# A change to a kernel

A Trainium2 kernel in raw Bass. Each change is traced through the code before it is run; then its result is given, and at the end why.

## The inputs

From the reference program:

~~~python
kernel_name = 'mk_audio_tower_d4_tok_audfeat256_r4_b3e719'
~~~

The reference program's inputs, by name, type and shape:

~~~text
x: float32 [16, 250, 64]
L0_tok_W_qry: float32 [64, 64]
L0_tok_W_key: float32 [64, 64]
L0_tok_v: float32 [64]
L0_tok_b: float32 [64]
L0_attn_Wq: float32 [64, 64]
L0_attn_bq: float32 [64]
L0_attn_Wk: float32 [64, 64]
L0_attn_bk: float32 [64]
L0_attn_Wv: float32 [64, 64]
L0_attn_bv: float32 [64]
L0_ffn_attention_mask: float32 [8, 1, 1, 1024]
L0_ffn_wr: float32 [64, 1]
L0_ffn_br: float32 [1]
L0_ffn_w1: float32 [64, 256]
L0_ffn_b1: float32 [256]
L0_ffn_w2: float32 [256, 64]
L0_ffn_b2: float32 [64]
L1_attn_Wqkv: float32 [192, 64]
L1_attn_bqkv: float32 [192]
L1_attn_Wproj: float32 [64, 64]
L1_attn_bproj: float32 [64]
L1_attn_temperature: float32 [1, 8, 1, 1]
L1_ffn_Wr: float32 [64, 64]
L1_ffn_br: float32 [64]
L1_ffn_W1: float32 [64, 64, 128]
L1_ffn_b1: float32 [64, 128]
L1_ffn_W2: float32 [64, 128, 64]
L1_ffn_b2: float32 [64, 64]
L2_attn_W_Q: float32 [64, 64]
L2_attn_W_K: float32 [64, 64]
L2_attn_W_V: float32 [64, 64]
L2_ffn_Wr: float32 [64, 8]
L2_ffn_br: float32 [8]
L2_ffn_W1: float32 [8, 64, 64]
L2_ffn_b1: float32 [8, 64]
L2_ffn_g1: float32 [8, 64]
L2_ffn_be1: float32 [8, 64]
L2_ffn_m1: float32 [8, 64]
L2_ffn_v1: float32 [8, 64]
L2_ffn_W2: float32 [8, 64, 64]
L2_ffn_b2: float32 [8, 64]
L2_ffn_g2: float32 [8, 64]
L2_ffn_be2: float32 [8, 64]
L2_ffn_m2: float32 [8, 64]
L2_ffn_v2: float32 [8, 64]
L2_ffn_Wo: float32 [8, 64, 64]
L2_ffn_bo: float32 [8, 64]
L3_attn_ln_gamma: float32 [64]
L3_attn_ln_beta: float32 [64]
L3_attn_Wq: float32 [64, 64]
L3_attn_bq: float32 [64]
L3_attn_Wk: float32 [64, 64]
L3_attn_bk: float32 [64]
L3_attn_Wv: float32 [64, 64]
L3_attn_bv: float32 [64]
L3_attn_Wpos: float32 [64, 64]
L3_attn_bpos: float32 [64]
L3_attn_Wo: float32 [64, 64]
L3_attn_bo: float32 [64]
L3_attn_u_bias: float32 [1, 4, 1, 16]
L3_attn_v_bias: float32 [1, 4, 1, 16]
L3_ffn_W1: float32 [64, 256]
L3_ffn_b1: float32 [256]
L3_ffn_Wg: float32 [256, 8]
L3_ffn_bg: float32 [8]
L3_ffn_Wd: float32 [8, 256, 64]
L3_ffn_bd: float32 [8, 64]
~~~

## The kernel

This version passes the check below. Parts that the changes do not touch are left out, as marked.

~~~python
from contextlib import ExitStack
import numpy as np
import concourse.bass as bass
from concourse import mybir
F32 = mybir.dt.float32
I32 = mybir.dt.int32
U32 = mybir.dt.uint32
BF16 = mybir.dt.bfloat16
ALU = mybir.AluOpType
ACT = mybir.ActivationFunctionType
AX = mybir.AxisListType
SEQS, FRAMES, FEAT, WINDOW = 16, 250, 64, 9
POS = FRAMES - WINDOW + 1
PAIRS = SEQS // 2
COLS = PAIRS * POS
TILE = POS // 2
TILES = 2 * PAIRS
CHUNK = 4 * TILE
CHUNKS = COLS // CHUNK
# ... lines 20 to 22 left out
def chunk(c):
    return slice(c * CHUNK, (c + 1) * CHUNK)
def tile(j):
    return slice(j * TILE, (j + 1) * TILE)
class Stage:
# ... lines 28 to 38 left out
    def sb(self, name, shape, dt=F32):
        return self.ctx.enter_context(self.nc.sbuf_tensor(f"{self.name}_{name}", shape, dt))
    def sem(self, name):
        self.sems.append(self.nc.alloc_semaphore(f"{self.name}_{name}"))
        return self.sems[-1]
# ... lines 44 to 52 left out
        for name, (group, r, at, k) in where.items():
# ... lines 54 to 65 left out
def layer_norm(nc, name, h, x, w, ps, group=None):
# ... lines 67 to 122 left out
def window_attention(nc, x_dram, h, w, ps):
    with Stage(nc, "win") as s:
# ... lines 125 to 131 left out
        total = s.sb("total", [TILE, TILES * 2])
# ... lines 133 to 136 left out
        sum_ready, hidden_ready, scores_ready, scores_kept = s.sem("sum_ready"), s.sem("hidden_ready"), s.sem("scores_ready"), s.sem("scores_kept")
        turned, top_ready, less_top, exp_ready = s.sem("turned"), s.sem("top_ready"), s.sem("less_top"), s.sem("exp_ready")
# ... lines 139 to 142 left out
        with nc.Block() as block:
# ... lines 144 to 170 left out
                    mm = pe.transpose(ps[4][0:TILE, 18 * j:18 * j + 18], scores[:, tile(j)], w["ident"][0:18, 0:18])
# ... lines 172 to 174 left out
                    mm = pe.transpose(ps[j // 4][0:18, tile(j % 4)], token[:, 2 * j:2 * j + 2, :], w["ident"][0:TILE, 0:TILE])
# ... lines 176 to 187 left out
            def _(act):
# ... lines 189 to 198 left out
                for c in range(CHUNKS):
                    act.wait_ge(scores_ready, c + 1)
                    act.activation(scores[:, chunk(c)], ps[c][32 * c:32 * c + 18, :CHUNK], ACT.Copy).then_inc(scores_kept, 1)
# ... lines 202 to 204 left out
                for c in range(CHUNKS):
                    act.wait_ge(rows_turned, c + 1)
                    act.activation(weight_rows[0:18, chunk(c)], ps[c][0:18, :CHUNK], ACT.Copy).then_inc(rows_kept, 1)
            @block.vector
            def _(dve):
# ... lines 210 to 214 left out
                for o in range(WINDOW):
                    dve.tensor_tensor(hidden[:, o], query[:], key[:, :, o:o + POS], ALU.add).then_inc(sum_ready, 1)
                dve.wait_ge(turned, 1)
                got = ps[4][0:TILE, 0:18 * TILES].rearrange("p (a o) -> p a o", o=WINDOW)
                dve.tensor_reduce(top[:], got, AX.X, ALU.max).then_inc(top_ready, 1)
                dve.wait_ge(top_ready, 1)
                dve.tensor_tensor(token[:], got, top[:].unsqueeze(2).to_broadcast([TILE, 2 * TILES, WINDOW]), ALU.subtract).then_inc(less_top, 1)
                dve.wait_ge(exp_ready, 1)
                dve.tensor_reduce(total[:], token[:], AX.X, ALU.add).then_inc(total_ready, 1)
                dve.wait_ge(total_ready, 1)
                dve.reciprocal(top[:], total[:]).then_inc(inverse_ready, 1)
# ... lines 226 to 252 left out
def batch_axis_attention(nc, h, x, w, ps):
    blocks, hd = 8, 8
    with Stage(nc, "mix") as s:
# ... lines 256 to 260 left out
        total = s.sb("total", [TILE, 2 * blocks])
        inverse = s.sb("inverse", [TILE, 2 * blocks])
# ... lines 263 to 266 left out
        qkv_ready, qkv_kept = s.sem("qkv_ready"), s.sem("qkv_kept")
        q_top, q_less, q_exp, q_total, q_inverse, q_scaled = (
            s.sem(n) for n in ("q_top", "q_less", "q_exp", "q_total", "q_inverse", "q_scaled"))
        key_entry_ready, key_entry_kept, value_entry_ready, value_entry_kept = (
            s.sem(n) for n in ("key_entry_ready", "key_entry_kept", "value_entry_ready", "value_entry_kept"))
        key_top_ready, key_exp, key_inverse_ready, key_scaled = (
            s.sem(n) for n in ("key_top_ready", "key_exp", "key_inverse_ready", "key_scaled"))
        value_row_ready, value_row_kept, key_row_ready, key_row_kept = (
            s.sem(n) for n in ("value_row_ready", "value_row_kept", "key_row_ready", "key_row_kept"))
        q_entry_ready, q_entry_kept, context_ready, context_kept = (
            s.sem(n) for n in ("q_entry_ready", "q_entry_kept", "context_ready", "context_kept"))
        mixed_ready, mixed_kept, back_ready, h_ready = (s.sem(n) for n in ("mixed_ready", "mixed_kept", "back_ready", "h_ready"))
# ... lines 279 to 281 left out
        with nc.Block() as block:
            @block.tensor
            def _(pe):
# ... lines 285 to 288 left out
                def turn(name, first, ready):
                    for b in range(4):
                        for k in range(4):
                            src = pos_major[name][:, b // 2, 4 * (b % 2) + k].rearrange("p r j -> p (r j)")
                            mm = pe.transpose(ps[first + b][:, tile(k)], src, w["ident"][0:TILE, 0:TILE])
                        mm.then_inc(ready, 1)
# ... lines 295 to 297 left out
                            mm = pe.transpose(ps[first + b][0:TILE, 128 * k:128 * k + 128], entry_major[name][:, tile(4 * b + k)], w["ident"])
# ... lines 299 to 328 left out
                for j in range(TILES):
                    src = mixed[:, j % 2, 2 * (j // 2):2 * (j // 2) + 2].rearrange("p r h j -> p (r h j)")
                    mm = pe.transpose(ps[j // 4][:, tile(j % 4)], src, w["ident"][0:TILE, 0:TILE])
                    if j % 4 == 3:
                        mm.then_inc(back_ready, 1)
            @block.scalar
            def _(act):
                for b in range(4):
                    act.wait_ge(key_entry_ready, b + 1)
                    act.activation(entries("key", b), ps[b][:, :CHUNK].rearrange("p (k c) -> p k c", k=4), ACT.Copy).then_inc(key_entry_kept, 1)
# ... lines 339 to 345 left out
                for b in range(4):
                    act.wait_ge(key_row_ready, b + 1)
                    act.activation(row_major["key"][:, 4 * b:4 * b + 4, :], ps[b][0:TILE, :].rearrange("p (k e) -> p k e", k=4), ACT.Copy).then_inc(key_row_kept, 1)
                for b in range(4):
                    act.wait_ge(q_entry_ready, b + 1)
                    act.activation(entries("query", b), ps[4 + b][:, :CHUNK].rearrange("p (k c) -> p k c", k=4), ACT.Copy).then_inc(q_entry_kept, 1)
                for n in range(2):
                    act.wait_ge(context_ready, n + 1)
                    act.activation(context[:, 4 * n:4 * n + 4, :], ps[n][:].rearrange("p (a n) -> p a n", a=4), ACT.Copy).then_inc(context_kept, 1)
            @block.vector
            def _(dve):
                for j in range(TILES):
                    dve.wait_ge(qkv_ready, j + 1)
                    for i, n in enumerate(("query", "key", "value")):
                        got = ps[j % 8][0:TILE, 128 * i:128 * i + 128].rearrange("p (a h j) -> p h a j", a=2, h=blocks)
                        bias = w["mix_qkvb"][0:TILE, 64 * i:64 * i + 64].rearrange("p (h j) -> p h j", h=blocks).unsqueeze(2).to_broadcast([TILE, blocks, 2, hd])
                        dve.tensor_tensor(pos_major[n][:, j % 2, :, 2 * (j // 2):2 * (j // 2) + 2], got, bias, ALU.add).then_inc(qkv_kept, 1)
# ... lines 363 to 369 left out
                for b in range(4):
                    dve.wait_ge(value_entry_ready, b + 1)
                    dve.tensor_copy(entries("value", b), ps[4 + b][:, :CHUNK].rearrange("p (k c) -> p k c", k=4)).then_inc(value_entry_kept, 1)
                dve.wait_ge(q_exp, 1)
                dve.tensor_reduce(total[:], wide, AX.X, ALU.add).then_inc(q_total, 1)
                dve.wait_ge(q_total, 1)
                dve.reciprocal(inverse[:], total[:]).then_inc(q_inverse, 1)
                dve.wait_ge(q_inverse, 1)
                dve.tensor_scalar(top[:], inverse[:], float(SEQS * hd) ** 0.5, None, ALU.mult).then_inc(q_inverse, 1)
                dve.wait_ge(key_exp, blocks)
                dve.reciprocal(key_inverse[:], key_total[:]).then_inc(key_inverse_ready, 1)
# ... lines 381 to 386 left out
                for b in range(4):
                    dve.wait_ge(value_row_ready, b + 1)
                    dve.tensor_copy(row_major["value"][:, 4 * b:4 * b + 4, :], ps[4 + b][0:TILE, :].rearrange("p (k e) -> p k e", k=4)).then_inc(value_row_kept, 1)
                for t in range(2):
                    for n in range(2):
                        dve.wait_ge(mixed_ready, 2 * t + n + 1)
                        dst = mixed[:, t, :, 4 * n:4 * n + 4].rearrange("p r h j -> p h r j")
                        dve.tensor_copy(dst, ps[4 + 2 * t + n][0:TILE, :].rearrange("p (h r j) -> p h r j", h=4, r=SEQS)).then_inc(mixed_kept, 1)
                for c in range(CHUNKS):
                    dve.wait_ge(back_ready, c + 1)
                    dve.tensor_tensor(h[:, chunk(c)], h[:, chunk(c)], ps[c][:, :CHUNK], ALU.add).then_inc(h_ready, 1)
                dve.wait_ge(h_ready, CHUNKS)
def top_half_ffn(nc, h, x, w, ps):
    kept_tokens = max(1, int(0.5 * POS)) - 1
    with Stage(nc, "cap") as s:
# ... lines 402 to 410 left out
        score_ready, score_kept, score_spread = s.sem("score_ready"), s.sem("score_kept"), s.sem("score_spread")
        counted, rank_ready, gate_ready = s.sem("counted"), s.sem("rank_ready"), s.sem("gate_ready")
        gate_spread, gate_kept = s.sem("gate_spread"), s.sem("gate_kept")
        up_ready, up_kept, down_ready = s.sem("up_ready"), s.sem("up_kept"), s.sem("down_ready")
        gated, h_plus_x, h_ready = s.sem("gated"), s.sem("h_plus_x"), s.sem("h_ready")
        with nc.Block() as block:
            @block.tensor
            def _(pe):
# ... lines 419 to 422 left out
                for b in range(8):
                    for k in range(4):
                        j = 4 * (b % 4) + k
                        mm = pe.transpose(ps[b][0:TILE, tile(k)], score[:, j, b // 4].unsqueeze(1).to_broadcast([TILE, TILE]), w["ident"][0:TILE, 0:TILE])
# ... lines 427 to 435 left out
                for c in range(CHUNKS):
                    for k in range(4):
                        mm = pe.transpose(ps[c][:, tile(k)], gate_wide[:, 4 * c + k].rearrange("p a f -> p (a f)"), w["ident"][0:TILE, 0:TILE])
# ... lines 439 to 447 left out
            def _(act):
# ... lines 449 to 452 left out
                for c in range(CHUNKS):
                    act.wait_ge(gate_spread, c + 1)
                    act.activation(gate_f[:, chunk(c)], ps[c][:, :CHUNK], ACT.Copy).then_inc(gate_kept, 1)
            @block.vector
            def _(dve):
# ... lines 458 to 483 left out
                for c in range(CHUNKS):
                    dve.wait_ge(gated, c + 1)
                    dve.tensor_tensor(h[:, chunk(c)], h[:, chunk(c)], out[:, chunk(c)], ALU.add).then_inc(h_ready, 1)
                dve.wait_ge(h_ready, CHUNKS)
            @block.gpsimd
            def _(pool):
                pool.tensor_tensor(h[:], h[:], x[:], ALU.add).then_inc(h_plus_x, 1)
def taylor_attention(nc, h, x, w, ps):
    heads, hd, feats, group = 8, 8, 45, 8
    eps = 1e-12
    scale = float(hd) ** 0.25
    seqs = 2 * TILES
    with Stage(nc, "tay") as s:
# ... lines 497 to 518 stand in the diff
            flat = phi.rearrange("p a h f -> p (a h) f")
            at = 0
            for i in range(hd):
                k = hd - i
                last = eng.tensor_tensor(flat[:, :, at:at + k], flat[:, :, 36 + i:37 + i].to_broadcast([TILE, n * heads, k]),
                                         flat[:, :, 36 + i:44], ALU.mult)
                at += k
                last.then_inc(done, 1)
        with nc.Block() as block:
            @block.tensor
            def _(pe):
                for j in range(TILES):
# ... lines 531 to 585 stand in the diff
                act.activation(squares, qkv[:, 0:2].rearrange("p i j a f -> p i (j a) f"), ACT.Square).then_inc(squared, 1)
                act.wait_ge(norm2_ready, 1)
                act.activation(norm[:, 0], norm2[:, 0], ACT.Sqrt, scale=scale * scale).then_inc(norm_ready, 1)
# ... lines 589 to 602 stand in the diff
                    dve.wait_ge(qkv_ready, j + 1)
                    dve.tensor_tensor(qkv[:, :, j].rearrange("p i a f -> p i (a f)"), ps[j % 8][0:TILE, 0:384].rearrange("p (i f) -> p i f", i=3),
                                      w["tay_qkvb"][0:TILE, :].rearrange("p (i f) -> p i f", i=3), ALU.add).then_inc(qkv_kept, 1)
                dve.wait_ge(squared, 1)
                dve.tensor_reduce(norm2[:].rearrange("p i a h -> p (i a h)"), squares.rearrange("p i a (h e) -> p (i a h) e", e=hd), AX.X, ALU.add).then_inc(norm2_ready, 1)
                dve.wait_ge(norm_ready, 2)
                dve.tensor_scalar(norm[:], norm[:], eps, None, ALU.max).then_inc(norm_safe, 1)
                dve.wait_ge(norm_safe, 1)
                dve.reciprocal(norm2[:], norm[:]).then_inc(norm_inverse, 1)
                dve.wait_ge(norm_inverse, 1)
                dve.tensor_scalar(factor[:, 1], norm2[:, 1], scale, None, ALU.mult).then_inc(factor_ready, 1)
                dve.scalar_tensor_tensor(factor[:, 0], norm2[:, 0], scale * scale, w["tay_temp"][0:TILE, :].unsqueeze(1).to_broadcast([TILE, seqs, heads]),
                                         ALU.mult, ALU.mult).then_inc(factor_ready, 1)
                dve.wait_ge(factor_ready, 2)
# ... lines 617 to 647 stand in the diff
                    lo = group * n
                    pool.tensor_tensor(phi_q[:, n % 2, :, :, 36:44], vectors(0, lo, group),
                                       factor[:, 0, lo:lo + group].unsqueeze(3).to_broadcast([TILE, group, heads, hd]), ALU.mult).then_inc(query_unit, 1)
                    pool.wait_ge(query_unit, n + 1)
                    products(pool, phi_q[:, n % 2], group, query_products)
def expert_routing(nc, x, w, ps, r):
    cols = 2 * TILES
    tokens = r["tokens"]
    with Stage(nc, "route") as s:
        token_major = s.sb("token_major", [TILE, cols, FEAT])
        logits = s.sb("logits", [TILE, cols, EXPERTS])
        best = s.sb("best", [TILE, cols, 8])
        best_at = s.sb("best_at", [TILE, cols, 8], U32)
# ... lines 661 to 666 left out
        before = s.sb("before", [TILE, EXPERTS, cols], BF16)
        keep = s.sb("keep", [TILE, EXPERTS, cols], BF16)
        earlier = s.sb("earlier", [TILE, TILE], BF16)
# ... lines 670 to 681 left out
        split = s.sb("split", [TILE, 2, cols * 2])
# ... lines 683 to 687 left out
        (logits_ready, logits_kept, token_ready, token_kept, best_ready, index_ready, chosen_ready, gap_ready, ratio_ready,
         gates_ready, hot_ready, picked_ready, consts_ready, running_ready, before_ready, counts_ready, count_steps, prefix_ready,
         places_ready, product_ready, slot_ready, split_ready, hot_tiles, source_ready, low_kept, expert_turned, expert_kept,
         combine_ready, combine_turned, combine_kept, stored) = (s.sem(n) for n in (
# ... lines 692 to 694 left out
             "combine_ready combine_turned combine_kept stored").split())
        with nc.Block() as block:
            @block.tensor
            def _(pe):
# ... lines 699 to 702 left out
                for j in range(TILES):
                    mm = pe.transpose(ps[4 + j // 4][0:TILE, 128 * (j % 4):128 * (j % 4) + 128], x[:, tile(j)], w["ident"])
# ... lines 705 to 715 left out
                pe.transpose(ps[4][0:1, 128:256], expert_col[:], w["ident"]).then_inc(expert_turned, 1)
# ... lines 717 to 726 left out
                    mm = pe.transpose(ps[j // 4][:, tile(j % 4)], combine[:, 2 * j:2 * j + 2].rearrange("p a e -> p (a e)"), w["ident"][0:TILE, 0:TILE])
# ... lines 728 to 730 left out
            def _(act):
                act.activation(earlier[:], w["moe_tri"][0:TILE, :], ACT.Copy).then_inc(consts_ready, 1)
                act.activation(ones[:], w["moe_ones"][0:TILE, :], ACT.Copy).then_inc(consts_ready, 1)
                for b in range(4):
                    act.wait_ge(token_ready, b + 1)
                    act.activation(token_major[:, 8 * b:8 * b + 8].rearrange("p a f -> p (a f)"), ps[4 + b][0:TILE, :], ACT.Copy).then_inc(token_kept, 1)
# ... lines 737 to 739 left out
                act.activation(r["expert"][:], ps[4][0:1, 128:256], ACT.Copy).then_inc(expert_kept, 1)
                act.wait_ge(source_ready, 4)
                act.activation(low_digit[:], ps[6][:, 0:128], ACT.Copy).then_inc(low_kept, 1)
                for c in range(CHUNKS):
                    act.wait_ge(combine_turned, c + 1)
                    act.activation(r["combine_t"][:, chunk(c)], ps[c][:, :CHUNK], ACT.Copy).then_inc(combine_kept, 1)
            @block.vector
            def _(dve):
# ... lines 748 to 767 left out
                dve.reciprocal(r["gates"][:, 0], denominator[:]).then_inc(gates_ready, 1)
# ... lines 769 to 810 left out
                dve.tensor_copy(split[:], split_i[:]).then_inc(split_ready, 1)
                dve.wait_ge(split_ready, 3)
                iota = w["iota"][0:TILE, :].unsqueeze(1).to_broadcast([TILE, cols, 128])
                for half in range(2):
# ... lines 815 to 817 left out
                    dve.tensor_tensor(lane_hot, iota, split[:, 0, mine].unsqueeze(2).to_broadcast([TILE, cols, 128]), ALU.is_equal).then_inc(hot_tiles, 1)
                    dve.tensor_tensor(tile_hot, iota, split[:, 1, mine].unsqueeze(2).to_broadcast([TILE, cols, 128]), ALU.is_equal).then_inc(hot_tiles, 1)
# ... lines 820 to 842 left out
def expert_tables(nc, w, ps, r, experts_in):
    ring, group = 8, 4
    rounds = TABLE_TILES // ring
    with Stage(nc, "table") as s:
# ... lines 847 to 852 left out
        rows_here = s.sem("rows_here")
        rows_turned, rows_kept, hidden_ready, hidden_kept, hidden_turned, hidden_t_kept, out_ready, out_kept, ones_ready = (
            s.sem(n) for n in "rows_turned rows_kept hidden_ready hidden_kept hidden_turned hidden_t_kept out_ready out_kept ones_ready".split())
        stored = [s.sem(f"stored{g}") for g in range(2)]
        w1, w2 = r["w1"], r["w2"]
        table = r["table"].rearrange("(t l) f -> l t f", l=128)
        with nc.Block() as block:
# ... lines 860 to 867 left out
            def _(pe):
# ... lines 869 to 894 left out
                def second_product(i, step):
                    registers, expert = experts_of(i, step)
                    for g in range(2):
# ... lines 898 to 901 left out
                        mm.then_inc(out_ready, 1)
# ... lines 903 to 910 left out
                pe.wait_ge(ones_ready, 1)
# ... lines 912 to 920 left out
            def _(dve):
                dve.memset(rows_t[FEAT:FEAT + 1], 1.0).then_inc(ones_ready, 1)
# ... lines 923 to 936 left out
            def _(act):
# ... lines 938 to 941 left out
                def keep_out(i):
                    for g in range(2):
                        act.wait_ge(out_ready, i * 2 + (g + 1))
# ... lines 945 to 962 left out
def expert_sum(nc, h, w, ps, r):
    cols = 2 * TILES
    with Stage(nc, "sum") as s:
        rows_in = s.sb("rows_in", [TILE, cols, 2, FEAT])
        total = s.sb("total", [TILE, cols, FEAT])
        gathered = [s.pool_dma_sem(f"gathered{c}") for c in range(CHUNKS)]
        scaled, total_ready, out_ready, h_ready = s.sem("scaled"), s.sem("total_ready"), s.sem("out_ready"), s.sem("h_ready")
# ... lines 970 to 997 left out
                        mm = pe.matmul(ps[c][:, tile(k)], total[:, 2 * j:2 * j + 2].rearrange("p a f -> p (a f)"), w["ident"][0:TILE, 0:TILE],
                                       start=False, stop=(k == 3), skip_group_check=True)
# ... lines 1000 to 1019 left out
def retention(nc, h, x, w, ps):
    wide = POS + TILE
    with Stage(nc, "ret") as s:
        query = s.sb("query", [128, COLS])
        key = s.sb("key", [128, COLS])
        turned = s.sb("turned", [128, 2, COLS])
        value = s.sb("value", [TILE, TILES, 128])
        kept = s.sb("kept", [TILE, 4, wide])
        (q_ready, q_scaled, rotated, value_ready, value_kept, score_ready, score_kept, out_ready, h_ready) = (
            s.sem(n) for n in "q_ready q_scaled rotated value_ready value_kept score_ready score_kept out_ready h_ready".split())
        with nc.Block() as block:
            @block.tensor
            def _(pe):
# ... lines 1033 to 1045 left out
                def scores(q):
# ... lines 1047 to 1050 left out
                    at = POS * p
                    pe.matmul(ps[4 + q % 4][0:TILE, 0:POS], key[half, tile(2 * p)], query[half, at:at + POS], start=True, stop=True)
                    pe.matmul(ps[4 + q % 4][0:TILE, POS:wide], key[half, tile(2 * p + 1)], query[half, at + TILE:at + POS], start=True, stop=True).then_inc(score_ready, 1)
                def outputs(q):
                    p, a = q // 2, q % 2
                    pe.wait_ge(score_kept, q + 1)
                    dst = ps[p // 2][64 * a:64 * a + 64, POS * (p % 2):POS * (p % 2) + POS]
                    pe.matmul(dst, value[:, 2 * p, 64 * a:64 * a + 64], kept[:, q % 4, 0:POS], start=True, stop=False)
                    pe.matmul(dst[:, TILE:], value[:, 2 * p + 1, 64 * a:64 * a + 64], kept[:, q % 4, POS:wide], start=False, stop=True).then_inc(out_ready, 1)
# ... lines 1060 to 1096 left out
def soft_mixture(nc, h, x, w, ps):
    experts = 8
    with Stage(nc, "mixture") as s:
# ... lines 1100 to 1103 left out
        total = s.sb("total", [TILE, 2])
        inverse = s.sb("inverse", [TILE, 2])
# ... lines 1106 to 1117 left out
        def norm(name, layer):
            at = experts * (2 * "g b m v e".split().index(name) + layer)
# ... lines 1120 to 1130 left out
                        mm = pe.transpose(ps[4 + b][:, tile(k)], gate[:, k % 2, 2 * b + k // 2].unsqueeze(1).to_broadcast([TILE, 128]), w["ident"][0:TILE, 0:TILE])
                    mm.then_inc(gate_spread, 1)
                for t in range(2):
                    mm = pe.transpose(ps[1][0:experts, tile(t)], gate[:, t], w["ident"][0:TILE, 0:TILE])
# ... lines 1135 to 1230 left out
def relative_attention(nc, h, x, w, ps):
    heads, hd, reach, near = 4, 16, 30, TILE + 29
    first_near = [0, POS - near]
    with Stage(nc, "rel") as s:
# ... lines 1235 to 1238 left out
        value = s.sb("value", [TILE, TILES, 2 * heads, 2 * hd])
# ... lines 1240 to 1251 left out
        total = s.sb("total", [TILE, 3, heads])
        inverse = s.sb("inverse", [TILE, 3, heads])
# ... lines 1254 to 1263 left out
        with nc.Block() as block:
# ... lines 1265 to 1339 left out
            def _(pool):
# ... lines 1341 to 1343 left out
                for n in range(heads * CHUNKS):
                    hh, c = n // CHUNKS, n % CHUNKS
                    pool.wait_ge(turn_scaled, 2 * n + 2)
                    pool.tensor_tensor(turn_a[:, hh, chunk(c)], turn_a[:, hh, chunk(c)], turn_b[:, n % 2], ALU.add).then_inc(turned, 1)
# ... lines 1348 to 1350 left out
        with nc.Block() as block:
            @block.tensor
            def _(pe):
# ... lines 1354 to 1372 left out
                            mm = pe.transpose(ps[4 + b][0:TILE, tile(k)], scores[:, u % 3, 2 * b + k // 2, tile(k % 2)], w["ident"][0:TILE, 0:TILE])
# ... lines 1374 to 1392 left out
                for c in range(CHUNKS):
                    for a in range(2):
                        mm = pe.matmul(ps[c][64 * a:64 * a + 64, :CHUNK], w["rel_o"], mixed[:, a, chunk(c)], start=True, stop=True, tile_position=(0, 64 * a))
                    mm.then_inc(out_ready, 1)
            @block.scalar
            def _(act):
                def exps(u):
# ... lines 1400 to 1402 left out
                    for hh in range(heads):
                        row = scores[:, u % 3, hh]
                        act.activation(row, row, ACT.Exp, bias=top[:, u % 3, hh:hh + 1], accum_out=total[:, u % 3, hh:hh + 1]).then_inc(exp_ready, 1)
                def keep_probs(u):
                    for b in range(2):
# ... lines 1408 to 1410 left out
                        act.activation(probs_t[:, u % 2, b], ps[4 + b][0:TILE, :CHUNK], ACT.Copy).then_inc(prob_kept, 1)
                def keep_mixed(u):
                    p, a, t = unit[u]
                    act.wait_ge(mixed_ready, u + 1)
                    act.activation(mixed[:, a, tile(2 * p + t)], ps[6 + u % 2][:, 0:TILE], ACT.Copy).then_inc(mixed_kept, 1)
# ... lines 1416 to 1423 left out
            def _(dve):
                def keep_scores(u):
                    p, a, t = unit[u]
                    j, at = 2 * p + t, first_near[t]
# ... lines 1428 to 1451 left out
                def invert(u):
# ... lines 1453 to 1455 left out
                    dve.reciprocal(inverse[:, u % 3], total[:, u % 3]).then_inc(inverse_ready, 1)
# ... lines 1457 to 1463 left out
                for c in range(CHUNKS):
                    dve.wait_ge(out_ready, c + 1)
                    dve.scalar_tensor_tensor(h[:, chunk(c)], ps[c][:, :CHUNK], w["rel_ob"], h[:, chunk(c)], ALU.add, ALU.add).then_inc(h_ready, 1)
                dve.wait_ge(h_ready, CHUNKS)
            @block.gpsimd
            def _(pool):
                for u in range(units):
                    pool.wait_ge(inverse_ready, u + 1)
                    pool.tensor_tensor(scores[:, u % 3], scores[:, u % 3], inverse[:, u % 3].unsqueeze(2).to_broadcast([TILE, heads, POS]), ALU.mult).then_inc(prob_ready, 1)
def best_expert_ffn(nc, h, x, w, ps, out_dram):
    experts, blocks = 8, 2
    cols = 2 * TILES
    with Stage(nc, "top1") as s:
# ... lines 1477 to 1480 left out
        total = s.sb("total", [TILE, cols])
        inverse = s.sb("inverse", [TILE, cols])
# ... lines 1483 to 1486 left out
        (up_ready, up_kept, logits_ready, steps, exp_ready, gate_turned, gate_kept, y_ready, y_scaled, rest_ready, y_summed,
         final_ready, stored) = (s.sem(n) for n in (
             "up_ready up_kept logits_ready steps exp_ready gate_turned gate_kept y_ready y_scaled rest_ready y_summed final_ready stored").split())
        with nc.Block() as block:
            @block.tensor
            def _(pe):
# ... lines 1493 to 1503 left out
                def experts_of(n):
                    if n >= 4:
                        pe.wait_ge(y_scaled, n - 3)
                    for m in range(blocks):
                        mm = pe.matmul(ps[4 + n % 4][0:TILE, :], hidden[:, m, n % 2, tile(n // 2)], w["top_d"][:, 512 * m:512 * m + 512], start=(m == 0), stop=(m == 1))
                    mm.then_inc(y_ready, 1)
# ... lines 1510 to 1516 left out
                        mm = pe.transpose(ps[b % 4][0:experts, tile(k)], prob[:, 4 * b + k], w["ident"][0:TILE, 0:TILE])
                    mm.then_inc(gate_turned, 1)
                pe.wait_ge(gate_kept, 8)
                for n in range(cols):
# ... lines 1521 to 1524 left out
                    pe.matmul(ps[n % 4][0:TILE, 0:FEAT], h[:, tile(n // 2)], w["ident"][:, 64 * (n % 2):64 * (n % 2) + 64], start=False, stop=True).then_inc(rest_ready, 1)
            @block.scalar
            def _(act):
# ... lines 1528 to 1533 left out
                for b in range(8):
                    act.wait_ge(gate_turned, b + 1)
                    act.activation(gate_t[:, 4 * b:4 * b + 4], ps[b % 4][0:experts, :CHUNK].rearrange("p (k n) -> p k n", k=4), ACT.Copy).then_inc(gate_kept, 1)
            @block.vector
            def _(dve):
# ... lines 1539 to 1546 left out
                dve.tensor_reduce(total[:], prob[:], AX.X, ALU.add).then_inc(steps, 1)
                dve.wait_ge(steps, 4)
                dve.reciprocal(inverse[:], total[:]).then_inc(steps, 1)
                dve.wait_ge(steps, 5)
                dve.tensor_tensor(prob[:], prob[:], inverse[:].unsqueeze(2).to_broadcast(wide), ALU.mult).then_inc(steps, 1)
# ... lines 1552 to 1564 left out
                for n in range(cols):
                    dve.wait_ge(y_ready, n + 1)
                    if n >= 4:
                        dve.wait_ge(y_summed, n - 3)
                    dve.tensor_tensor(scaled[:, n % 4], ps[4 + n % 4][0:TILE, :].rearrange("p (e f) -> p e f", e=experts),
                                      prob[:, n].unsqueeze(2).to_broadcast([TILE, experts, FEAT]), ALU.mult).then_inc(y_scaled, 1)
                    dve.wait_ge(y_scaled, n + 1)
# ... lines 1572 to 1578 left out
            def _(sp):
                for p in range(PAIRS):
# ... lines 1581 to 1587 left out
def diagonal(a):
    k, n = a.shape
    out = np.zeros((2 * k, 2 * n), a.dtype)
    out[:k, :n] = a
    out[k:, n:] = a
    return out
def column(v):
    return both(v.reshape(-1, 1))
def rows(v, n=128):
    return np.broadcast_to(v.reshape(1, -1), (n, v.size))
def parts(i):
    f = np.float32
    out = []
    def add(group, name, a):
        out.append((group, name, np.ascontiguousarray(a, dtype=f)))
    half = np.arange(128) // 64
    add(0, "ident", np.eye(128, dtype=f))
    add(1, "win_q", diagonal(i["L0_tok_W_qry"]))
    add(1, "win_k", diagonal(i["L0_tok_W_key"]))
    add(1, "win_b", column(i["L0_tok_b"]))
    v = np.zeros((128, WINDOW, 18), f)
# ... lines 1609 to 1611 left out
    add(1, "win_v", v.reshape(128, -1))
    sel = np.zeros((128, WINDOW, 128), f)
# ... lines 1614 to 1616 left out
    add(1, "win_out", sel.reshape(128, -1))
    add(0, "mean", (half[:, None] == half[None, :]) / 64.0)
    var = np.zeros((128, TILES, 32), f)
    outm = np.zeros((128, TILES, 128), f)
# ... lines 1621 to 1624 left out
    add(0, "var_rows", var.reshape(128, -1))
    add(0, "rows_out", outm.reshape(128, -1))
    add(0, "ln_eps", np.full((128, 1), LN_EPS))
    add(2, "mix_qkv", np.concatenate([diagonal(i[f"L0_attn_W{n}"].T) for n in "qkv"], 1))
    add(2, "mix_qkvb", rows(np.concatenate([i[f"L0_attn_b{n}"] for n in "qkv"])))
    add(2, "cap_r", diagonal(i["L0_ffn_wr"]))
    add(2, "cap_br", rows(i["L0_ffn_br"]))
    add(2, "cap_1", diagonal(i["L0_ffn_w1"]))
    add(2, "cap_b1", i["L0_ffn_b1"].reshape(2, 128).T)
    w2 = np.zeros((128, 2, 2, 2, 64), f)
    for a in range(2):
        w2[:, a, :, a, :] = i["L0_ffn_w2"].reshape(2, 128, 64).transpose(1, 0, 2)
    add(2, "cap_2", w2.reshape(128, -1))
    add(2, "cap_b2", column(i["L0_ffn_b2"]))
    n = np.arange(POS)
    add(2, "cap_earlier", np.concatenate([n[None, :] < (t * TILE + np.arange(TILE))[:, None] for t in range(2)], 1))
    add(3, "tay_qkv", np.concatenate([diagonal(i["L1_attn_Wqkv"][64 * n:64 * n + 64].T) for n in range(3)], 1))
    add(3, "tay_qkvb", rows(np.concatenate([np.concatenate([i["L1_attn_bqkv"][64 * n:64 * n + 64]] * 2) for n in range(3)])))
    add(3, "tay_temp", rows(i["L1_attn_temperature"]))
    coef = []
# ... lines 1645 to 1655 stand in the diff
    add(4, "moe_b2", diagonal(i["L1_ffn_b2"]))
    n = np.arange(TILE)
    add(4, "moe_tri", n[:, None] < n[None, :])
    add(4, "moe_ones", np.ones((128, 128)))
    add(0, "iota", rows(np.arange(128)))
    add(0, "iota_p", np.arange(128).reshape(-1, 1))
    add(4, "moe_high", (n // 2).reshape(-1, 1))
    add(4, "moe_low", (n % 2)[:, None] * 32 + np.repeat(np.arange(32), 2)[None, :])
    swap = np.arange(64) ^ 1
    add(5, "ret_q", diagonal(i["L2_attn_W_Q"]))
    add(5, "ret_qs", diagonal(i["L2_attn_W_Q"][:, swap]))
    add(5, "ret_k", diagonal(i["L2_attn_W_K"]))
    add(5, "ret_ks", diagonal(i["L2_attn_W_K"][:, swap]))
    add(5, "ret_v", diagonal(i["L2_attn_W_V"]))
# ... lines 1670 to 1673 left out
    sign = np.tile(np.array([-1, 1], f), 32)[:, None]
# ... lines 1675 to 1684 left out
    for n, name in ((1, "W1"), (2, "W2"), (3, "Wo")):
        add(6, f"soft_{n}", np.concatenate([diagonal(a) for a in i["L2_ffn_" + name]], 1))
    add(6, "bn", np.concatenate([both(i[f"L2_ffn_{n}{layer}"].T) for n in ("g", "b", "m", "v", "be") for layer in (1, 2)], 1))
# ... lines 1688 to 1690 left out
    for n in "qkv":
        add(7, "rel_" + n, diagonal(i[f"L3_attn_W{n}"].T))
    wo = np.zeros((4, 32, 64), f)
    wo[:, :16] = i["L3_attn_Wo"].T.reshape(4, 16, 64)
    add(7, "rel_o", wo.reshape(128, 64))
    u, v = (np.ascontiguousarray(i[f"L3_attn_{n}_bias"]).reshape(64) for n in "uv")
# ... lines 1697 to 1702 left out
    add(7, "rel_pos_t", np.concatenate([wpos.T] * 2, 1))
    omega = np.exp(np.arange(0, 64, 2) * (-np.log(10000.0) / 64))
    ends = np.zeros((64, 2))
# ... lines 1706 to 1710 left out
    h8 = np.zeros((128, 8))
# ... lines 1712 to 1714 left out
    add(7, "rel_pos", np.concatenate([diagonal(a) for a in cut], 1))
    add(7, "rel_pos_s", np.concatenate([diagonal(a[:, swap]) for a in cut], 1))
# ... lines 1717 to 1734 left out
def pack(i):
    where, blocks, at, groups = {}, [], 0, {}
    for group, name, a in sorted(parts(i), key=lambda p: p[0]):
# ... lines 1738 to 1744 left out
    return np.concatenate(blocks, 1), where, [groups[g] for g in sorted(groups)]
# ... lines 1746 to 1755 left out
        ps = [ctx.enter_context(nc.psum_tensor(f"bank{b}", [128, 512], F32)) for b in range(8)]
# ... lines 1757 to 1791 left out
~~~

## The check

Each version is built for the chip and then run in the instruction-level simulator with its race detector on. The run must end, and the outputs must be finite and agree with the reference within bounds. A version can fail by a data race, a semaphore race, a deadlock, NaN or inf, wrong values, a read of memory that it has not written, or a refusal by the build. The simulator fills memory that was never written with NaN and refuses most reads of bytes that still belong to an earlier tile.

## Change 1, to the kernel above

~~~diff
--- before.py
+++ after.py
@@ -497,22 +497,24 @@
         qkv = s.sb("qkv", [TILE, 3, TILES, 2, FEAT])
         phi_k = s.sb("phi_k", [TILE, seqs, heads, feats])
         phi_q = s.sb("phi_q", [TILE, 2, group, heads, feats])
-        value = s.sb("value", [TILE, seqs, heads, hd + 1])
+        value_wide = s.sb("value", [TILE, seqs * heads * (hd + 1) + 14])
+        value = value_wide[:, 0:seqs * heads * (hd + 1)].rearrange("p (a h e) -> p a h e", a=seqs, h=heads)
         norm2 = s.sb("norm2", [TILE, 2, seqs, heads])
         norm = s.sb("norm", [TILE, 2, seqs, heads])
         factor = s.sb("factor", [TILE, 2, seqs, heads])
-        kv = s.sb("kv", [90, SEQS, 4, 18])
+        kv_turned = s.sb("kv_turned", [128, SEQS, 90])
+        kv = s.sb("kv", [90, SEQS, 128])
         phi_t = s.sb("phi_t", [90, 4, 4, TILE])
-        inverse = s.sb("inverse", [TILE, 2, 4 * heads])
-        y = s.sb("y", [TILE, TILES, 2, heads, hd])
-        y_f = s.sb("y_f", [128, COLS])
+        inverse = s.sb("inverse", [128, 2, CHUNK])
+        y = s.sb("y", [128, 2, CHUNK])
+        y_scaled = s.sb("y_scaled", [128, 2, CHUNK])
         squares = phi_k[:].rearrange("p a h f -> p (a h f)")[:, 0:2 * seqs * FEAT].rearrange("p (i a f) -> p i a f", i=2, a=seqs)
         (qkv_ready, qkv_kept, squared, norm2_ready, norm_ready, norm_safe, norm_inverse, factor_ready, value_ready, ones_ready,
-         key_unit, query_unit, key_products, query_products, kv_ready, kv_kept, turned, turned_kept, y_ready, y_inverse, y_kept,
-         back_ready, back_kept, out_ready, h_ready) = (s.sem(n) for n in (
+         key_unit, query_unit, key_products, query_products, kv_ready, kv_kept, kv_back, kv_masked, turned, turned_kept, y_ready,
+         y_kept, sum_ready, y_inverse, y_done, out_ready, h_ready) = (s.sem(n) for n in (
              "qkv_ready qkv_kept squared norm2_ready norm_ready norm_safe norm_inverse factor_ready value_ready ones_ready "
-             "key_unit query_unit key_products query_products kv_ready kv_kept turned turned_kept y_ready y_inverse y_kept "
-             "back_ready back_kept out_ready h_ready").split())
+             "key_unit query_unit key_products query_products kv_ready kv_kept kv_back kv_masked turned turned_kept y_ready "
+             "y_kept sum_ready y_inverse y_done out_ready h_ready").split())
         def vectors(i, lo, n):
             return qkv[:, i].rearrange("p j a (h e) -> p (j a) h e", h=heads)[:, lo:lo + n]
         def products(eng, phi, n, done):
@@ -531,55 +533,67 @@
                     if j >= 8:
                         pe.wait_ge(qkv_kept, j - 7)
                     pe.matmul(ps[j % 8][0:TILE, 0:384], x[:, tile(j)], w["tay_qkv"], start=True, stop=True).then_inc(qkv_ready, 1)
-                pe.wait_ge(key_products, hd)
-                pe.wait_ge(ones_ready, 4)
+                pe.wait_ge(ones_ready, 5)
                 pe.wait_ge(value_ready, 1)
                 pe.wait_ge(qkv_kept, TILES)
                 for n in range(4):
+                    pe.wait_ge(key_products, hd * (n // 2 + 1))
                     for k in range(4):
                         p, a = 2 * n + k // 2, k % 2
-                        for g in range(4):
-                            for t in range(2):
-                                col = 2 * (2 * p + t) + a
-                                mm = pe.matmul(ps[n][0:90, 72 * k + 18 * g:72 * k + 18 * g + 18],
-                                               phi_k[:, col, 2 * g:2 * g + 2].rearrange("p h f -> p (h f)"),
-                                               value[:, col, 2 * g:2 * g + 2].rearrange("p h f -> p (h f)"), start=(t == 0), stop=(t == 1))
+                        for t in range(2):
+                            col = 2 * (2 * p + t) + a
+                            for g in range(4):
+                                at = 72 * col + 18 * g
+                                mm = pe.matmul(ps[n][32 * g:32 * g + 32, 90 * k:90 * k + 90], value_wide[:, at:at + 32],
+                                               phi_k[:, col, 2 * g:2 * g + 2].rearrange("p h f -> p (h f)"), start=(t == 0), stop=(t == 1), tile_position=(0, 32 * g))
                     mm.then_inc(kv_ready, 1)
-                def outputs(col):
-                    p, k = col // 4, col % 4
-                    pe.wait_ge(turned_kept, col + 1)
-                    if k == 0:
-                        pe.wait_ge(kv_kept, p // 2 + 1)
-                        if p == 0:
-                            pe.wait_ge(kv_kept, 4)
-                        if p >= 4:
-                            pe.wait_ge(y_kept, p - 3)
-                    for g in range(4):
-                        mm = pe.matmul(ps[p % 4][0:TILE, 72 * k + 18 * g:72 * k + 18 * g + 18], phi_t[:, col % 4, g, :],
-                                       kv[:, 2 * p + col % 2, g, :], start=True, stop=True)
-                    mm.then_inc(y_ready, 1)
-                for col in range(seqs):
+                for n in range(4):
+                    pe.wait_ge(kv_kept, n + 1)
+                    for k in range(4):
+                        mm = pe.transpose(ps[4 + n][0:90, 128 * k:128 * k + 128], kv_turned[:, 4 * n + k], w["ident"])
+                    mm.then_inc(kv_back, 1)
+                def turn(col):
                     if col % group == 0:
                         pe.wait_ge(query_products, hd * (col // group + 1))
-                    if col >= 4:
+                    if col < 4:
+                        pe.wait_ge(kv_masked, col + 1)
+                    else:
                         pe.wait_ge(turned_kept, col - 3)
                     for g in range(4):
                         mm = pe.transpose(ps[4 + col % 4][0:90, tile(g)],
                                           phi_q[:, (col // group) % 2, col % group, 2 * g:2 * g + 2].rearrange("p h f -> p (h f)"),
                                           w["ident"][0:TILE, 0:TILE])
                     mm.then_inc(turned, 1)
+                def outputs(col):
+                    c, k, a = col // group, col % group // 2, col % 2
+                    pe.wait_ge(turned_kept, col + 1)
+                    if k == 0 and c >= 2:
+                        pe.wait_ge(h_ready, c - 1)
+                        pe.wait_ge(y_inverse, 2 * (c - 2) + a + 1)
+                    for g in range(4):
+                        mm = pe.matmul(ps[2 * (c % 2) + a][32 * g:32 * g + 32, tile(k)], kv[:, 2 * (col // 4) + a, 32 * g:32 * g + 32], phi_t[:, col % 4, g, :],
+                                       start=True, stop=True, tile_position=(0, 32 * g))
+                    mm.then_inc(y_ready, 1)
+                def sums(u):
+                    pe.wait_ge(y_kept, u + 1)
+                    pe.matmul(ps[u % 4][:, :CHUNK], w["tay_sum"], y[:, u % 2], start=True, stop=True).then_inc(sum_ready, 1)
+                def project(c):
+                    pe.wait_ge(y_done, 2 * c + 2)
+                    for a in range(2):
+                        pe.matmul(ps[2 * (c % 2)][64 * a:64 * a + 64, :CHUNK], w["tay_o"], y_scaled[:, a], start=True, stop=True, tile_position=(0, 64 * a)).then_inc(out_ready, 1)
+                for col in range(seqs + 2):
+                    if col < seqs:
+                        turn(col)
                     if col >= 2:
                         outputs(col - 2)
-                outputs(seqs - 2)
-                outputs(seqs - 1)
-                pe.wait_ge(y_kept, PAIRS)
-                for j in range(TILES):
-                    mm = pe.transpose(ps[4 + j // 4][:, tile(j % 4)], y[:, j].rearrange("p a h e -> p (a h e)"), w["ident"][0:TILE, 0:TILE])
-                    if j % 4 == 3:
-                        mm.then_inc(back_ready, 1)
-                for c in range(CHUNKS):
-                    pe.wait_ge(back_kept, c + 1)
-                    pe.matmul(ps[c][:, :CHUNK], w["tay_o"], y_f[:, chunk(c)], start=True, stop=True).then_inc(out_ready, 1)
+                    if col % group == 3 and col >= group:
+                        sums(2 * (col // group) - 2)
+                        sums(2 * (col // group) - 1)
+                    if col % group == 1 and col >= 2 * group:
+                        project(col // group - 2)
+                sums(2 * CHUNKS - 2)
+                sums(2 * CHUNKS - 1)
+                project(CHUNKS - 1)
             @block.scalar
             def _(act):
                 act.wait_ge(qkv_kept, TILES)
@@ -589,14 +603,24 @@
                 act.activation(norm[:, 1], norm2[:, 1], ACT.Sqrt).then_inc(norm_ready, 1)
                 act.wait_ge(ones_ready, 2)
                 act.activation(value[:, :, :, 1:], vectors(2, 0, seqs), ACT.Copy, scale=1.0 / POS).then_inc(value_ready, 1)
+                for n in range(4):
+                    act.wait_ge(kv_ready, n + 1)
+                    act.activation(kv_turned[:, 4 * n:4 * n + 4], ps[n][:, 0:360].rearrange("p (s f) -> p s f", f=90), ACT.Copy).then_inc(kv_kept, 1)
+                def keep_y(u):
+                    act.wait_ge(y_ready, group * (u // 2) + group - 1 + u % 2)
+                    if u >= 2:
+                        act.wait_ge(y_done, u - 1)
+                    act.activation(y[:, u % 2], ps[u % 4][:, :CHUNK], ACT.Copy).then_inc(y_kept, 1)
                 for col in range(seqs):
+                    if col % group == 2 and col >= group:
+                        keep_y(2 * (col // group) - 2)
+                        keep_y(2 * (col // group) - 1)
                     act.wait_ge(turned, col + 1)
                     if col >= 4:
                         act.wait_ge(y_ready, col - 3)
                     act.activation(phi_t[:, col % 4], ps[4 + col % 4][0:90, :CHUNK].rearrange("p (g n) -> p g n", g=4), ACT.Copy).then_inc(turned_kept, 1)
-                for c in range(CHUNKS):
-                    act.wait_ge(back_ready, c + 1)
-                    act.activation(y_f[:, chunk(c)], ps[4 + c][:, :CHUNK], ACT.Copy).then_inc(back_kept, 1)
+                keep_y(2 * CHUNKS - 2)
+                keep_y(2 * CHUNKS - 1)
             @block.vector
             def _(dve):
                 for j in range(TILES):
@@ -617,31 +641,36 @@
                 dve.wait_ge(ones_ready, 1)
                 dve.tensor_tensor(phi_k[:, :, :, 36:44], vectors(1, 0, seqs), factor[:, 1].unsqueeze(3).to_broadcast([TILE, seqs, heads, hd]), ALU.mult).then_inc(key_unit, 1)
                 dve.wait_ge(key_unit, 1)
-                products(dve, phi_k[:], seqs, key_products)
+                for n in range(2):
+                    products(dve, phi_k[:, seqs // 2 * n:seqs // 2 * n + seqs // 2], seqs // 2, key_products)
                 for n in range(4):
-                    dve.wait_ge(kv_ready, n + 1)
-                    dve.tensor_tensor(kv[:, 4 * n:4 * n + 4].rearrange("p s g f -> p (s g) f"), ps[n][0:90, 0:288].rearrange("p (s f) -> p s f", f=18),
-                                      w["tay_coef"][0:90, :].unsqueeze(1).to_broadcast([90, 16, 18]), ALU.mult).then_inc(kv_kept, 1)
-                for p in range(PAIRS):
-                    dve.wait_ge(y_ready, 4 * p + 4)
-                    got = ps[p % 4][0:TILE, 0:288].rearrange("p (n e) -> p n e", e=hd + 1)
-                    dve.reciprocal(inverse[:, p % 2].unsqueeze(2), got[:, :, 0:1]).then_inc(y_inverse, 1)
-                    dve.wait_ge(y_inverse, p + 1)
-                    dve.tensor_tensor(y[:, 2 * p:2 * p + 2].rearrange("p j a h e -> p (j a h) e"), got[:, :, 1:],
-                                      inverse[:, p % 2].unsqueeze(2).to_broadcast([TILE, 4 * heads, hd]), ALU.mult).then_inc(y_kept, 1)
-                for c in range(CHUNKS):
-                    dve.wait_ge(out_ready, c + 1)
-                    dve.scalar_tensor_tensor(h[:, chunk(c)], ps[c][:, :CHUNK], w["tay_ob"], h[:, chunk(c)], ALU.add, ALU.add).then_inc(h_ready, 1)
+                    dve.wait_ge(kv_back, n + 1)
+                    dve.tensor_tensor(kv[:, 4 * n:4 * n + 4], ps[4 + n][0:90, :].rearrange("p (s f) -> p s f", f=128),
+                                      w["tay_coef"][0:90, :].unsqueeze(1).to_broadcast([90, 4, 128]), ALU.mult).then_inc(kv_masked, 1)
+                def add_chunk(c):
+                    dve.wait_ge(out_ready, 2 * c + 2)
+                    dve.scalar_tensor_tensor(h[:, chunk(c)], ps[2 * (c % 2)][:, :CHUNK], w["tay_ob"], h[:, chunk(c)], ALU.add, ALU.add).then_inc(h_ready, 1)
+                for u in range(2 * CHUNKS):
+                    if u >= 2 and u % 2 == 0:
+                        add_chunk(u // 2 - 1)
+                    dve.wait_ge(sum_ready, u + 1)
+                    dve.reciprocal(inverse[:, u % 2], ps[u % 4][:, :CHUNK]).then_inc(y_inverse, 1)
+                    dve.wait_ge(y_inverse, u + 1)
+                    if u >= 2:
+                        dve.wait_ge(out_ready, u - u % 2)
+                    dve.tensor_tensor(y_scaled[:, u % 2], y[:, u % 2], inverse[:, u % 2], ALU.mult).then_inc(y_done, 1)
+                add_chunk(CHUNKS - 1)
                 dve.wait_ge(h_ready, CHUNKS)
             @block.gpsimd
             def _(pool):
                 pool.wait_ge(norm2_ready, 1)
                 pool.memset(phi_k[:, :, :, 44:45], 1.0).then_inc(ones_ready, 1)
                 pool.memset(value[:, :, :, 0:1], 1.0 / POS).then_inc(ones_ready, 1)
+                pool.memset(value_wide[:, seqs * heads * (hd + 1):], 0.0).then_inc(ones_ready, 1)
                 pool.memset(phi_q[:, 0, :, :, 44:45], 1.0).then_inc(ones_ready, 1)
                 pool.memset(phi_q[:, 1, :, :, 44:45], 1.0).then_inc(ones_ready, 1)
                 pool.wait_ge(factor_ready, 2)
-                pool.wait_ge(ones_ready, 4)
+                pool.wait_ge(ones_ready, 5)
                 for n in range(seqs // group):
                     if n >= 2:
                         pool.wait_ge(turned, group * (n - 1))
@@ -1645,11 +1674,17 @@
     for a in range(8):
         coef += [0.5] + [1.0] * (7 - a)
     coef += [8.0 ** 0.5] * 8 + [8.0]
-    m = np.zeros((2, 45, 2, 9), f)
+    m = np.zeros((2, 45, 4, 32), f)
     for a in range(2):
-        m[a, :, a, :] = np.array(coef)[:, None]
-    add(3, "tay_coef", m.reshape(90, 18))
-    add(3, "tay_o", diagonal(i["L1_attn_Wproj"].T))
+        m[a, :, :, 9 * a:9 * a + 9] = np.array(coef)[:, None, None]
+    add(3, "tay_coef", m.reshape(90, 128))
+    wo = np.zeros((4, 32, 64), f)
+    wo[:, 1:9], wo[:, 10:18] = (i["L1_attn_Wproj"].T.reshape(4, 2, 8, 64)[:, n] for n in range(2))
+    add(3, "tay_o", wo.reshape(128, 64))
+    total = np.zeros((128, 4, 32), f)
+    for g in range(4):
+        total[32 * g, g, :], total[32 * g, g, 9:18], total[32 * g + 9, g, 9:18] = 1, 0, 1
+    add(3, "tay_sum", total.reshape(128, 128))
     add(3, "tay_ob", column(i["L1_attn_bproj"]))
     add(4, "moe_r", diagonal(i["L1_ffn_Wr"]))
     add(4, "moe_br", rows(i["L1_ffn_br"]))
~~~

### Trace

1. The diff, hunk by hunk. POS=242, TILE=121, CHUNK=484, CHUNKS=4, seqs=32, group=8.
- Buffers: `value` becomes a view of `value_wide` [121, 2318]. New `kv_turned` [128,16,90]; `kv` is [90,16,128]; `inverse`, `y`, `y_scaled` are [128,2,484]; `y_f` goes. Semaphores `kv_back`, `kv_masked`, `sum_ready`, `y_done` come in, `back_*` go.
- PE: kv product with swapped operands into four quadrants of `ps[0..3]`, transposes into `ps[4..7]`, then `turn`, `outputs`, `sums`, `project`.
- ACT: copies into `kv_turned`, `keep_y`, no `y_f` copies.
- DVE: key products in halves, masking, `add_chunk`, reciprocal and product per unit u.
- Pool: one extra memset, `ones_ready` counts to 5.
- Weights: `tay_coef` [90,128], `tay_o` [128,64], new `tay_sum` [128,128].

2. Names and space. The tuple and the string both hold 27 names in the same order, from `kv_kept kv_back kv_masked turned` to `y_done out_ready h_ready`. Buffer bytes per partition: new 24576+46080+23040+9272+6144+5760+8192+7744+3·3872 = 142424, old 137600. Weights add 174 columns, 696 bytes. The total with the other resident tensors cannot be formed; the weight placement lines are left out. Growth of these buffers is about 4.7 KiB.

3. Does `value_wide[:, at:at+32]` run out of bounds or read unwritten bytes? The largest `at` is 72·31+54 = 2286, and 2286+32 = 2318, the exact width. Columns 18..31 of a slice are the next heads' values, or the 14 pad columns at the end. Pool writes entry 0 of each head and the pad; ACT writes entries 1..8. PE holds `wait_ge(ones_ready, 5)` and `wait_ge(value_ready, 1)`; five Pool memsets raise the count to 5. Every byte is written and finite.

4. Key products in halves. `products` increments once per i, so 8 per call. PE needs 8 for n=0,1 and 16 for n=2,3. For n=1, p reaches 3 and col = 2·(2·3+1)+1 = 15, the last of the first half; for n=3 it is 31. DVE then writes columns 16..31 while PE reads 0..15: disjoint bytes.

5. Does interleaving four accumulation groups in one bank lose a partial sum? Quadrant g of bank n sees start at t=0, an add at t=1, then the next k starts at other columns. The other three g write other quadrants. The Trainium skill's PSUM page makes the cleared region a bank times the written quadrants, so a start at g=1 leaves g=0 alone. M=32 at partition 32g agrees with `tile_position=(0, 32 * g)`; K=121 starts at row 0. No quadrant has two groups open. No explicit group check in the builder can be seen.

6. kv path. Slot 4n+k equals 2p+a. ACT copies `ps[n][:, 0:360]`, all 128 partitions written, after `kv_ready` n+1. PE waits `kv_kept` n+1 and transposes [128,90] to [90,128] at 128k; four fill 512 fp32, one bank. `ps[4..7]` were drained by `qkv_kept` 16. DVE masks after `kv_back` n+1. The mask row 45a+f keeps columns 32g+9a..+8 and zeroes 18..31, with coefficient length 36+8+1=45. This matches the (h f) row order.

7. `turn` and `outputs`. `turn(0..3)` waits `kv_masked` 1..4 before rewriting `ps[4..7]`; from col 4 it waits `turned_kept` col-3. `outputs(0)` runs at col 2 after `kv_masked` 3, needing only kv slots from n=0; `outputs(2)` onward follow `kv_masked` 4. Its index 2·(col//4)+a is 2p+a, and k=(col%8)//2 is the tile in the chunk. Banks 0..3 were freed because PE waited `kv_kept` 4.

8. Is bank reuse ordered? Unit u=2c+a uses bank u%4.
- u=0: columns 0,2,4,6 give `y_ready` 7, and `keep_y(0)` waits 8·0+7+0 = 7; u=1 waits 8. All 484 columns and 128 partitions are then written.
- `sums(0)` rewrites bank 0 only after `y_kept` 1. `project(0)` rewrites it after `y_done` 2, past the reciprocal.
- `outputs(16)` into bank 0 waits `h_ready` 1 and `y_inverse` 1; `outputs(17)` into bank 1 waits `y_inverse` 2.
- Chunk 3 waits `h_ready` 2 and `y_inverse` 3, 4. The last, `project(3)`, waits `y_done` 8 and nothing reuses its bank.
DVE is held at `out_ready` 2c+2, which both halves of the projection must raise, so it does not read the bank during the second matmul.

9. SBUF rings. `y[:, u%2]` is rewritten after `y_done` u-1, meaning product u-2 finished; `sums(u-2)` finished before it. `y_scaled[:, u%2]` is rewritten after `out_ready` u-u%2: u=2 and u=3 need 2, both reads of `project(0)`. For `inverse[:, 0]` at u=2, the waited `y_inverse` 2 came from an instruction queued behind product 0 on the strict-FIFO DVE, so the old read is over. `phi_t` reuse keeps `y_ready` col-3.

10. Can the reordered queues wait in a cycle?
- ACT at col 10 waits `y_ready` 8. PE gives it at its col 9, needing `turned_kept` 10 at most, already raised by ACT's cols 0..9.
- PE at col 11 waits `y_kept` 2, which that ACT step gives.
- PE at col 17 issues `outputs(15)`, then `project(0)` waits `y_done` 2, fed by the sums of col 11. ACT at col 18 needs `y_ready` 16, already issued.
- PE at col 18 waits `h_ready` 1: DVE's u=2 step begins with `add_chunk(0)`, fed by `project(0)`.
- Cols 19, 25, 26 and 27 repeat this with chunk 1: `sums(3)` leads to `y_done` 4, `project(1)`, `h_ready` 2, then `outputs(24)`.
- At the end, col 33 issues `outputs(31)` and `project(2)` with `y_done` 6 from sums 4,5 at col 27. ACT's `keep_y(7)` needs 32 and `y_done` 6; then sums 6,7 and `project(3)`. `add_chunk(3)` needs `out_ready` 8, exactly the eight increments.
Pool's `turned` waits are met by the cols of an earlier group.

11. Values. `tay_sum` maps output columns 0..8 and 18..31 of group g to row 32g and columns 9..17 to row 32g+9; the chained assignment leaves 1, 0, 1. Those rows are the denominators of the two heads. Is there a division by zero in the padding rows? They receive row 32g's denominator, so the reciprocal is finite and multiplies zero. `tay_o` has rows 1..8 and 10..17 from heads 2g and 2g+1, zero at denominator rows. Output partitions 64a are the pair's sequence a, columns the chunk in position order, as `h` expects.

12. Operand rules. The reciprocal and the mask product each take one PSUM tensor; Pool touches SBUF only; the matmul N is 90, 121 or 484, under 512; all data are fp32. The queues' added semaphores are each raised by one engine, in order.

13. Weighing. No fault follows from the printed lines. The riskiest new access is the reuse of banks 0..3 by outputs, sums and projection; `pe.wait_ge(h_ready, c - 1)` with `pe.wait_ge(y_inverse, 2 * (c - 2) + a + 1)` closes it. Left open are the unseen space total and any builder check on interleaved groups. The forecast is a pass.

Verdict before the run: it passes the check (chance of passing: 85 in 100).

### Result

The version passed the check.

## Why change 1 passed

A near version failed with a data race:

~~~text
PsumBankConflict: PSUM bank conflict (core 0): DVE READ(bank0) and the earlier PE WRITE(bank0) both use PSUM bank 0, partitions 0-31, and nothing orders them: the earlier instruction is PE instruction #889 and engine DVE is only synchronized with PE instructions through #888.
Prior Instruction I-2130 :  PE Matmult wait:S[tay_y_done]>=6 out=[dt.float32@bank0_set:[[512, 64], [1, 484]]] in=[dt.float32@tay_y_scaled_set:[[968, 128], [1, 484]], dt.float32@weights2_set+904:[[3297, 128], [1, 64]]] start_tensor_calc=True stop_tensor_calc=True tile_size=(128, 64) tile_position=(0, 0)  update:S[tay_out_ready]++1
[cut]
~~~

From that version to this one:

~~~diff
--- before.py
+++ after.py
@@ -592,5 +592,4 @@
                     if col % group == 1 and col >= 2 * group:
                         project(col // group - 2)
-                project(CHUNKS - 2)
                 sums(2 * CHUNKS - 2)
                 sums(2 * CHUNKS - 1)
~~~

The place most easily broken is the count on `out_ready`. `add_chunk(c)` waits only for `out_ready` at `2 * c + 2`, then reads bank `2 * (c % 2)`. This holds only if each chunk is projected once, two increments each, eight in all.

The PE loop runs `for col in range(seqs + 2)`, so its last trip is col 33. There `col % group == 1` holds and `project(col // group - 2)` is `project(2)`. The tail then needs just `sums(6)`, `sums(7)` and `project(CHUNKS - 1)`.

The near version added `project(CHUNKS - 2)` after the loop, a second `project(2)`. Its wait, `y_done` at 6, was already met, so it rewrote bank 0. The message names that write: PE #889, `S[tay_y_done]>=6`, tile_position (0, 0), with DVE ordered only through #888. #888 is likely the second half of the loop's `project(2)`, and the DVE read is likely `add_chunk(2)`, whose instruction is cut from the message.

The duplicate would also lift `out_ready` to 8 before `project(3)`, letting `add_chunk(3)` through early; no run isolates this.

The rule comes from the message, and the Trainium skill's PSUM page agrees: two engines on one bank and quadrant need an order.

On a chip. No chip run of this version is shown, and a pass in the simulator leaves that open.

The trace in hindsight. Steps 8 and 10 decided it: DVE is held at `out_ready` 2c+2, col 33 issues `project(2)`, and `add_chunk(3)` needs "exactly the eight increments". The recount gives 2·4 = 8.

Step 9 closes the reuse of `inverse` with the waited `y_inverse` 2 together with queue order. A line on semaphores alone exists: `add_chunk(0)` waits for `out_ready` 2, and `project(0)` waited for `y_done` 2, so products 0 and 1 had completed.

Step 13 calls the reuse of banks 0..3 by outputs, sums and projection the riskiest and cites only the waits in `outputs` as closing it; the near fault lay between `project` and `add_chunk` on the same banks. The pass settles, for build and simulator, the two doubts left open: the space total, resting on unprinted weight placement, and a builder check on interleaved groups.

To carry over. When work is software-pipelined into a loop with extra trips and a tail, list which index each final trip and each tail call handles, and check that every one is issued once, because a duplicate rewrites its PSUM bank and pushes the counting semaphore ahead of the reader's threshold.
